# A change to a kernel

A Trainium2 kernel in Tile for eight cores. Each change is traced through the code before it is run; then its result is given, and at the end why.

## The inputs

From the reference program:

~~~python
kernel_name = 'mk_seq_postln_d1_jaxref_r4_942cfd'
~~~

The reference program's inputs, by name, type and shape, before any split over the cores:

~~~text
L0_attn_x: bfloat16 [4, 2048, 256]
L0_attn_sin: bfloat16 [1369, 16]
L0_attn_cos: bfloat16 [1369, 16]
L0_attn_w_qkv: bfloat16 [256, 768]
L0_attn_b_qkv: bfloat16 [768]
L0_attn_w_proj: bfloat16 [256, 256]
L0_attn_b_proj: bfloat16 [256]
L0_ffn_w_gate: bfloat16 [704, 256]
L0_ffn_w_up: bfloat16 [704, 256]
L0_ffn_w_down: bfloat16 [256, 704]
~~~

## The kernel

This version passes the check below.

~~~python
import concourse.bass as bass
import concourse.tile as tile
from concourse import mybir
from concourse.masks import make_identity
F32 = mybir.dt.float32
BF16 = mybir.dt.bfloat16
I32 = mybir.dt.int32
ALU = mybir.AluOpType
ACTF = mybir.ActivationFunctionType
AX = mybir.AxisListType
N_TOK, C, H, DH = 2048, 256, 16, 16
N_ROPE = 1369
PREFIX = N_TOK - N_ROPE
OWN = N_TOK // 2
INTER = 704
GROUP = [list(range(8))]
ALL = ("core_a", "core_b", "hbm")
def input_shard_spec():
    return {
        "L0_attn_x": (("core_a", "core_b"), None, None),
        "L0_ffn_w_gate": (ALL, None),
        "L0_ffn_w_up": (ALL, None),
        "L0_ffn_w_down": (ALL, None),
    }
def kernel(tc, ins, outs):
    nc = tc.nc
    x = ins["L0_attn_x"]
    cos, sin = ins["L0_attn_cos"], ins["L0_attn_sin"]
    w_qkv, b_qkv = ins["L0_attn_w_qkv"], ins["L0_attn_b_qkv"]
    w_proj, b_proj = ins["L0_attn_w_proj"], ins["L0_attn_b_proj"]
    w_gate, w_up, w_down = ins["L0_ffn_w_gate"], ins["L0_ffn_w_up"], ins["L0_ffn_w_down"]
    out = outs[0]
    V, S, G, T, SY = nc.vector, nc.scalar, nc.gpsimd, nc.tensor, nc.sync
    from contextlib import ExitStack
    with ExitStack() as es:
        pool = lambda **k: es.enter_context(tc.tile_pool(**k))
        cst = pool(name="cst", bufs=1)
        dram = pool(name="dram", bufs=1, space=bass.MemoryType.DRAM)
        wk = pool(name="wk", bufs=3)
        pP = pool(name="pP", bufs=12)
        psS = es.enter_context(tc.psum_pool(name="psS", bufs=3))
        psO = es.enter_context(tc.psum_pool(name="psO", bufs=1))
        psM = es.enter_context(tc.psum_pool(name="psM", bufs=1))
        pid = SY.partition_id()
        half = pid % 2
        vpid = V.partition_id()
        vhalf = vpid % 2
        es.enter_context(tc.manual_schedule())
        csn = cst.tile([128, 2, 16, DH], BF16, name="csn")
        p0, j0 = PREFIX // 16, PREFIX % 16
        for i in range(2):
            V.memset(csn[0 : p0 + 1, i], 1.0 - i)
        xn = cst.tile([128, 16, C], BF16, name="xn")
        xv = x[0, :, :].rearrange("(p j) c -> p j c", j=16)
        wqkv = cst.tile([128, 2, 3 * C], BF16, name="wqkv")
        wv_ = w_qkv[:, :].rearrange("(c p) n -> p c n", p=128)
        bqkv = cst.tile([1, 3 * C], BF16, name="bqkv")
        bv_bc = cst.tile([128, C], BF16, name="bv_bc")
        bp_bc = cst.tile([128, C], BF16, name="bp_bc")
        wp = cst.tile([128, 2, C], BF16, name="wp")
        wgu = cst.tile([88, 2, C], BF16, name="wgu")
        wd = cst.tile([32, INTER], BF16, name="wd")
        for i, src in ((0, cos), (1, sin)):
            S.dma_start(
                out=csn[p0 + 1 : 128, i],
                in_=src[16 - j0 : N_ROPE, :].rearrange("(p j) d -> p j d", j=16),
            )
        for i, src in ((0, cos), (1, sin)):
            S.dma_start(out=csn[p0 : p0 + 1, i, j0:16, :], in_=src[0 : 16 - j0, :].unsqueeze(0))
        S.dma_start(out=wqkv[:, :, 0 : 2 * C], in_=wv_[:, :, 0 : 2 * C])
        for q in range(4):
            hf = half if q < 2 else (1 - half)
            SY.dma_start(
                out=xn[:, q * 4 : q * 4 + 4, :],
                in_=xv[:, bass.ds(hf * 8 + (q % 2) * 4, 4), :],
            )
            if q == 0:
                SY.dma_start(out=bqkv[:], in_=b_qkv[:].unsqueeze(0))
        S.dma_start(out=wqkv[:, :, 2 * C : 3 * C], in_=wv_[:, :, 2 * C : 3 * C])
        SY.dma_start(out=bv_bc[:], in_=b_qkv[2 * C : 3 * C].partition_broadcast(128))
        SY.dma_start(out=bp_bc[:], in_=b_proj[:].partition_broadcast(128))
        SY.dma_start(out=wp[:], in_=w_proj[:, :].rearrange("(c p) n -> p c n", p=128))
        SY.dma_start(out=wgu[:, 0, :], in_=w_gate[:, :])
        SY.dma_start(out=wgu[:, 1, :], in_=w_up[:, :])
        SY.dma_start(out=wd[:], in_=w_down[:, :])
        ident = cst.tile([128, 128], BF16, name="ident")
        make_identity(nc, ident[:])
        identf = cst.tile([128, 128], F32, name="identf")
        one1 = cst.tile([1, 1], BF16, name="one1")
        G.memset(one1[:], 1.0)
        warm = cst.tile([1, 1], F32, name="warm")
        S.activation(warm[:], one1[:], ACTF.Exp)
        mhalf = cst.tile([128, 8], F32, name="mhalf")
        xT = [cst.tile([128, 2, 512], BF16, name=f"xT{i}") for i in range(4)]
        Tt = [cst.tile([128, 512], BF16, name=f"Tt{i}") for i in range(4)]
        KT = [[cst.tile([128, 512], BF16, name=f"KT{h}_{i}") for i in range(4)] for h in range(4)]
        QT = [[cst.tile([128, 512], BF16, name=f"QT{h}_{i}") for i in range(2)] for h in range(4)]
        vA = [cst.tile([128, 4, H, 32], BF16, name=f"vA{i}") for i in range(4)]
        tn = [cst.tile([128, 4, 4, 2, DH], BF16, name=f"tn{i}") for i in range(4)]
        bx = cst.tile([128, 8, C], F32, name="bx")
        bias_row = cst.tile([1, 2, H, 32], BF16, name="bias_row")
        wQK = [cst.tile([128, 2, H, 32], BF16, name=f"wqk{i}") for i in range(2)]
        bqk = cst.tile([128, 8], F32, name="bqk")
        def spread(eng, dst, src):
            eng.tensor_copy(dst[..., 0:16], src)
            eng.tensor_scalar(out=dst[..., 16:24], in0=src[..., 8:16], scalar1=-1.0, scalar2=0.0, op0=ALU.mult, op1=ALU.add)
            eng.tensor_copy(dst[..., 24:32], src[..., 0:8])
        for i in range(2):
            b_ = bqkv[:, i * C : (i + 1) * C].rearrange("p (h d) -> p h d", d=DH)
            d_ = bias_row[:, i]
            G.tensor_copy(d_[:, :, 0:16], b_)
            G.tensor_scalar(out=d_[:, :, 16:24], in0=b_[:, :, 8:16], scalar1=-1.0, scalar2=0.0, op0=ALU.mult, op1=ALU.add)
            G.tensor_copy(d_[:, :, 24:32], b_[:, :, 0:8])
        G.tensor_copy(identf[:], ident[:])
        G.memset(mhalf[:], -0.5)
        for k in range(4):
            G.memset(vA[k][:, :, :, 16:32], 0.0)
            G.memset(vA[k][:, :, :, 16:17], 1.0)
        def w_prep(i, hs):
            for c in range(2):
                src = wqkv[:, c, i * C : (i + 1) * C].rearrange("p (h d) -> p h d", d=DH)[:, hs]
                d_ = wQK[i][:, c, hs]
                V.tensor_copy(d_[:, :, 0:16], src)
                V.tensor_scalar(out=d_[:, :, 16:24], in0=src[:, :, 8:16], scalar1=-1.0, scalar2=None, op0=ALU.mult)
                V.tensor_copy(d_[:, :, 24:32], src[:, :, 0:8])
        dup = cst.tile([128, 4, 2, DH], BF16, name="dup")
        idv = ident[:].rearrange("p (g e d) -> p g e d", g=4, e=2)
        for e in range(2):
            V.tensor_tensor(out=dup[:, :, e, :], in0=idv[:, :, 0, :], in1=idv[:, :, 1, :], op=ALU.add)
        def psum(slot, shape, dt, name):
            if slot == "S":
                return psS.tile(shape, dt, name=name, tag="S")
            return psM.tile(shape, dt, name=name, tag="M")
        def tn_build(pc):
            hf = vhalf if pc < 2 else (1 - vhalf)
            for i in range(2):
                V.tensor_copy(
                    tn[pc][:, :, :, i, :],
                    csn[:, i, bass.ds(hf * 8 + (pc % 2) * 4, 4), :].unsqueeze(2).to_broadcast([128, 4, 4, DH]),
                )
        def do_T(pc, eng, slot="S"):
            ps = psum(slot, [128, 4, 128], BF16, "tps")
            for j in range(4):
                T.transpose(ps[:, j, :], tn[pc][:, j].rearrange("p g i d -> p (g i d)"), ident[:])
            f = S.copy if eng == "S" else V.tensor_copy
            f(Tt[pc][:], ps[:].rearrange("p j t -> p (j t)"))
        def do_xT(pc, eng, slot="S"):
            ps = psum(slot, [128, 2, 4, 128], BF16, "xps")
            for j in range(4):
                for c in range(2):
                    T.transpose(ps[:, c, j, :], xn[:, pc * 4 + j, c * 128 : c * 128 + 128], ident[:])
            f = S.copy if eng == "S" else V.tensor_copy
            f(xT[pc][:], ps[:].rearrange("p c j t -> p c (j t)"))
        def qk_mm(i, hg, pc, slot):
            ps = psum(slot, [128, 512], F32, "qkps")
            for c in range(2):
                T.matmul(
                    ps[:], lhsT=wQK[i][:, c, hg * 4 : hg * 4 + 4, :].rearrange("p h e -> p (h e)"),
                    rhs=xT[pc][:, c, :], start=(c == 0), stop=(c == 1),
                )
            return ps
        def do_K(hg, pc, slot="M"):
            k_evac(hg, pc, qk_mm(1, hg, pc, slot))
        def k_evac(hg, pc, ps):
            V.scalar_tensor_tensor(
                out=KT[hg][pc][:], in0=ps[:], scalar=bqk[:, 4 + hg : 5 + hg], in1=Tt[pc][:], op0=ALU.add, op1=ALU.mult
            )
        def gen_Q(hg, pc, slot="M", eng="V"):
            yield ("M", 0)
            ps = qk_mm(0, hg, pc, slot)
            yield ("E", us(512))
            qq = wk.tile([128, 512], BF16, name="qq", tag="qq")
            V.scalar_tensor_tensor(
                out=qq[:], in0=ps[:], scalar=bqk[:, hg : hg + 1], in1=Tt[pc][:], op0=ALU.add, op1=ALU.mult
            )
            yield ("M", 0)
            ps2 = psum(slot, [128, 512], F32, "qdps")
            T.matmul(ps2[:], lhsT=dup[:].rearrange("p g e d -> p (g e d)"), rhs=qq[:], start=True, stop=True)
            yield ("E", us(512))
            (S.copy if eng == "S" else V.tensor_copy)(QT[hg][pc][:], ps2[:])
        def do_TX(pc):
            ps0 = psM.tile([128, 512], BF16, name="tps", tag="M")
            ps1 = psO.tile([128, 1024], BF16, name="xps", tag="O")
            for j in range(4):
                T.transpose(ps0[:, j * 128 : j * 128 + 128], tn[pc][:, j].rearrange("p g i d -> p (g i d)"), ident[:])
            for j in range(4):
                for c in range(2):
                    o = (c * 4 + j) * 128
                    T.transpose(ps1[:, o : o + 128], xn[:, pc * 4 + j, c * 128 : c * 128 + 128], ident[:])
            V.tensor_copy(Tt[pc][:], ps0[:])
            V.tensor_copy(xT[pc][:], ps1[:].rearrange("p (c t) -> p c t", c=2))
        def do_V4(pc):
            ps = psS.tile([128, 4, C], F32, name="vps", tag="S")
            for j in range(4):
                for c in range(2):
                    T.matmul(
                        ps[:, j], lhsT=xT[pc][:, c, j * 128 : j * 128 + 128],
                        rhs=wqkv[:, c, 2 * C : 3 * C], start=(c == 0), stop=(c == 1),
                    )
            V.tensor_tensor(
                out=vA[pc][:, :, :, 0:16], in0=ps[:].rearrange("p j (h d) -> p j h d", d=DH),
                in1=bv_bc[:].rearrange("p (h d) -> p h d", d=DH).unsqueeze(1).to_broadcast([128, 4, H, DH]), op=ALU.add,
            )
        us = lambda n: (70 + n) / 960.0
        def gen_quant(src, dst, P, nb, tg, half_scale=False, over=False):
            n = nb * 16
            yield ("D", us(n) + 0.4)
            am = wk.tile([P, nb], F32, name="am" + tg, tag="am" + tg)
            sc = wk.tile([P, nb], F32, name="sc" + tg, tag="sc" + tg)
            rc = wk.tile([P, nb], F32, name="rc" + tg, tag="rc" + tg)
            v = src if over else wk.tile([P, nb, 16], F32, name="v" + tg, tag="v" + tg)[:]
            m = wk.tile([P, nb, 16], F32, name="m" + tg, tag="m" + tg)
            bc = lambda t: t[:].unsqueeze(2).to_broadcast([P, nb, 16])
            V.tensor_reduce(out=am[:], in_=src, axis=AX.X, op=ALU.max, apply_absolute_value=True)
            V.tensor_scalar(out=sc[:], in0=am[:], scalar1=(1.0 / 6.0) * (1 + 4e-7), scalar2=1e-12, op0=ALU.mult, op1=ALU.max)
            V.reciprocal(rc[:], sc[:])
            yield ("D", us(n))
            V.tensor_tensor(out=v, in0=src, in1=bc(rc), op=ALU.mult)
            yield ("D", us(n / 2))
            V.tensor_scalar(out=m[:].bitcast(I32), in0=v.bitcast(I32), scalar1=0x7F800000, scalar2=None, op0=ALU.bitwise_and)
            yield ("D", us(n / 2))
            V.tensor_scalar(out=m[:], in0=m[:], scalar1=1.0, scalar2=1.5 * 2.0**22, op0=ALU.max, op1=ALU.mult)
            yield ("D", us(n))
            V.tensor_tensor(out=v, in0=v, in1=m[:], op=ALU.add)
            yield ("D", us(n))
            V.tensor_tensor(out=v, in0=v, in1=m[:], op=ALU.subtract)
            yield ("D", us(n))
            V.scalar_tensor_tensor(out=dst, in0=v, scalar=0.5 if half_scale else 1.0, in1=bc(sc), op0=ALU.mult, op1=ALU.mult)
        blk = lambda ap: ap.rearrange("p (b e) -> p b e", e=16)
        mine = cst.tile([128, 544], BF16, name="mine")
        every = cst.tile([128, 8, 544], BF16, name="every")
        DB = [(0, 128), (128, 256), (256, 352), (352, 480), (480, 608), (608, 704)]
        def gen_weights():
            gq = cst.tile([88, 2, C], BF16, name="gq")
            dq = cst.tile([32, INTER], BF16, name="dq")
            for i in range(2):
                yield from gen_quant(blk(wgu[:, i, :]), blk(gq[:, i, :]), 88, 16, "x", half_scale=(i == 1))
            wdf = wk.tile([32, INTER], F32, name="h", tag="h")
            G.tensor_copy(wdf[:], wd[:])
            yield from gen_quant(blk(wdf[:]), blk(dq[:]), 32, 44, "h", over=True)
            yield ("M", 0)
            ps = psM.tile([128, 544], BF16, name="wps", tag="M")
            for i in range(2):
                for c in range(2):
                    T.transpose(ps[:, (i * 2 + c) * 88 : (i * 2 + c + 1) * 88], gq[:, i, c * 128 : c * 128 + 128], ident[0:88, 0:88])
            for c, (a, b) in enumerate(DB):
                T.transpose(ps[0 : b - a, 352 + c * 32 : 384 + c * 32], dq[:, a:b], ident[0:32, 0:32])
            yield ("E", 1.2)
            V.memset(mine[96:128, :], 0.0)
            V.tensor_copy(mine[:, 0:352], ps[:, 0:352])
            for c, (a, b) in enumerate(DB):
                V.tensor_copy(mine[0 : b - a, 352 + c * 32 : 384 + c * 32], ps[0 : b - a, 352 + c * 32 : 384 + c * 32])
            with tc.collective(replica_groups=GROUP, shared_outs=[every[:]], sems=1) as cc:
                (recv,) = cc.sems
                cc.remote_dma_broadcast_einops(every[:], mine[:], remote_sem=recv, repeat="R p f -> S p R f")
                cc.wait_inc(recv, 16, acquire=[every[:]])
        CH = [(0, 256), (256, 256), (512, 128), (640, 128), (768, 128), (896, 128)]
        order = [(0, 0), (1, 0), (0, 1), (0, 2), (0, 3), (1, 1), (1, 2), (1, 3)] + [(ci, hg) for ci in (2, 3, 4, 5) for hg in range(4)]
        steps = []
        for n, (ci, hg) in enumerate(order):
            q0, Q = CH[ci]
            KS = 512 // Q
            for ktg in range(16 // KS):
                for pr in range(2):
                    steps.append((ci, q0, Q, hg, ktg * KS, KS, pr))
        NP = len(steps) // 2
        rsum = cst.tile([128, OWN // 128, H], F32, name="rsum")
        sts, Ps, ops, onat = {}, {}, {}, {}
        def emit_S(i):
            if i >= len(steps):
                return
            ci, q0, Q, hg, kt0, KS, pr = steps[i]
            for b in act + list(bg):
                if isinstance(b, Bg) and b.next and b.key in ((hg, "K"), (hg, "Q", q0 // 512)):
                    flush_m()
                    b.run()
            s = psS.tile([128, 2, 512], F32, name="sT", tag="S")
            qc = q0 % 512
            for k in range(KS):
                for gi in range(2):
                    r = 32 * (2 * pr + gi)
                    kt = kt0 + k
                    T.matmul(
                        s[:, gi, k * Q : (k + 1) * Q],
                        lhsT=KT[hg][kt // 4][r : r + 32, (kt % 4) * 128 : (kt % 4) * 128 + 128],
                        rhs=QT[hg][q0 // 512][r : r + 32, qc : qc + Q], start=True, stop=True,
                    )
            sts[i] = s
        def emit_E(i):
            p = pP.tile([128, 2, 512], BF16, name="pT", tag="P")
            S.activation(p[:], sts.pop(i)[:], ACTF.Exp, scale=0.25)
            Ps[i] = p
        def emit_PV(g):
            ci, q0, Q, hg, kt0, KS, _ = steps[2 * g]
            if kt0 == 0:
                if "oT" not in ops:
                    ops["oT"] = psO.tile([128, 2, 256], F32, name="oT", tag="O")
                ops[ci, hg] = ops["oT"][:, order.index((ci, hg)) % 2]
            o = ops[ci, hg]
            for k in range(KS):
                for pr in range(2):
                    p = Ps[2 * g + pr]
                    for gi in range(2):
                        h4 = 2 * pr + gi
                        kt = kt0 + k
                        T.matmul(
                            o[32 * h4 : 32 * h4 + 32, 0:Q], lhsT=vA[kt // 4][:, kt % 4, hg * 4 + h4, :],
                            rhs=p[:, gi, k * Q : (k + 1) * Q], start=(kt == 0), stop=(kt == 15),
                        )
            del Ps[2 * g], Ps[2 * g + 1]
            return kt0 + KS == 16
        def mtile(shape, dt, name):
            if tail_mode:
                return psS.tile(shape, dt, name=name, tag="S")
            return psM.tile(shape, dt, name=name, tag="M")
        def gen_finish_hg(ci, hg):
            q0, Q = CH[ci]
            nt = Q // 128
            o = ops.pop((ci, hg))
            if hg == 0:
                onat[ci] = wk.tile([128, nt, C], BF16, name="onat", tag="onat", bufs=4)
            yield ("D", us(Q))
            osb = wk.tile([128, Q], F32, name="osb", tag="osb")
            V.tensor_copy(osb[:], o[:, 0:Q])
            yield ("M", 0)
            ps = mtile([128, nt, 4, 32], F32, "onps")
            for t in range(nt):
                T.transpose(ps[:, t].rearrange("p g e -> p (g e)"), osb[:, t * 128 : t * 128 + 128], identf[:])
            yield ("E", 0.5)
            rc = rsum[:, q0 // 128 : q0 // 128 + nt, hg * 4 : hg * 4 + 4]
            V.reciprocal(rc, ps[:, :, :, 16])
            V.tensor_tensor(
                out=onat[ci][:, :, hg * 64 : hg * 64 + 64].rearrange("p t (g d) -> p t g d", d=DH),
                in0=ps[:, :, :, 0:16], in1=rc.unsqueeze(3).to_broadcast([128, nt, 4, DH]), op=ALU.mult,
            )
        tail_mode = []
        obs, left = {}, {}
        def gen_ln(src, dst, tg):
            yield ("D", us(256) + 0.3)
            st6 = wk.tile([128, 6], F32, name="st6" + tg, tag="st6" + tg)
            mv = wk.tile([128, 2], F32, name="mv" + tg, tag="mv" + tg)
            rs = wk.tile([128, 1], F32, name="rs" + tg, tag="rs" + tg)
            V.bn_stats(st6[:], src)
            V.bn_aggr(mv[:], st6[:])
            V.tensor_scalar(out=rs[:], in0=mv[:, 1:2], scalar1=1e-5, scalar2=None, op0=ALU.add)
            G.tensor_tensor(out=rs[:], in0=rs[:], in1=mhalf[:, 0:1], op=ALU.pow)
            yield ("L", 0.9)
            yield ("D", us(256))
            V.tensor_scalar(out=dst, in0=src, scalar1=mv[:, 0:1], scalar2=rs[:], op0=ALU.subtract, op1=ALU.mult)
        def send_out(ci):
            q0, Q = CH[ci]
            nt, j = Q // 128, q0 // 128
            every_o = wk.tile([128, 8, nt, C], BF16, name="every_o", tag="every_o", bufs=2)
            with tc.collective(replica_groups=GROUP, shared_outs=[every_o[:]], sems=1) as cc:
                (recv,) = cc.sems
                cc.remote_dma_broadcast_einops(
                    every_o[:].rearrange("p r t c -> p r (t c)"), obs[ci][:].rearrange("p t c -> p (t c)"),
                    remote_sem=recv, repeat="R p f -> S p R f",
                )
                cc.wait_inc(recv, 16, acquire=[every_o[:]])
            dst = out[:, :, :].rearrange("b (p h j) c -> p b h j c", h=2, p=128)
            last = ci == len(CH) - 1
            for r in range(8):
                e = S if last and r % 2 else SY
                e.dma_start(out=dst[:, r // 2, r % 2, j : j + nt, :], in_=every_o[:, r])
        def gen_ffn(ci, t, later, split=None):
            q0, Q = CH[ci]
            nt, j = Q // 128, q0 // 128 + t
            if t == 0:
                obs[ci] = wk.tile([128, nt, C], BF16, name="ob", tag="ob", bufs=3)
                left[ci] = nt
            yield ("M", 0)
            on = onat[ci]
            ps = mtile([128, 2, 128], BF16, "otps")
            for c in range(2):
                T.transpose(ps[:, c, :], on[:, t, c * 128 : c * 128 + 128], ident[:])
            yield ("E", us(128))
            oTb = wk.tile([128, 2, 128], BF16, name="oTb", tag="oTb")
            V.tensor_copy(oTb[:], ps[:])
            yield ("M", 0)
            yp = mtile([128, C], F32, "yp")
            for c in range(2):
                T.matmul(yp[:], lhsT=oTb[:, c, :], rhs=wp[:, c, :], start=(c == 0), stop=(c == 1))
            yield ("E", us(256))
            y = wk.tile([128, C], F32, name="y", tag="y")
            V.tensor_tensor(out=y[:], in0=yp[:], in1=bx[:, j, :], op=ALU.add)
            x1 = wk.tile([128, C], F32, name="x1", tag="x1")
            yield from gen_ln(y[:], x1[:], "a")
            xq = wk.tile([128, C], BF16, name="xq", tag="xq")
            yield from gen_quant(blk(x1[:]), blk(xq[:]), 128, 16, "x")
            yield ("M", 0)
            ps = mtile([128, 2, 128], BF16, "xqps")
            for c in range(2):
                T.transpose(ps[:, c, :], xq[:, c * 128 : c * 128 + 128], ident[:])
            yield ("E", us(128))
            xqT = wk.tile([128, 2, 128], BF16, name="xqT", tag="xqT")
            V.tensor_copy(xqT[:], ps[:])
            h = wk.tile([128, INTER], F32, name="h", tag="h")
            hq = wk.tile([128, INTER], BF16, name="hq", tag="hq")
            hqT = wk.tile([128, 6, 128], BF16, name="hqT", tag="hqT")
            if split is not None:
                y2 = psM.tile([128, C], F32, name="y2", tag="M")
                for s in range(2):
                    split(gen_half(s, xqT, h, hq, hqT, y2))
            for s in range(2 if split is None else 0):
                yield ("G", 2 * us(352))
                gu = psS.tile([128, 2, 512], F32, name="gu", tag="S")
                for i in range(2):
                    for c in range(2):
                        o = (i * 2 + c) * 88
                        T.matmul(
                            gu[:, i, 0:352], lhsT=xqT[:, c, :], rhs=every[:, 4 * s : 4 * s + 4, o : o + 88],
                            start=(c == 0), stop=(c == 1),
                        )
                def fin(gu=gu, s=s):
                    th = wk.tile([128, 352], F32, name="th", tag="th")
                    S.activation(th[:], gu[:, 0, 0:352], ACTF.Tanh, scale=0.5)
                    def rest():
                        V.scalar_tensor_tensor(
                            out=th[:], in0=th[:], scalar=1.0, in1=gu[:, 0, 0:352], op0=ALU.add, op1=ALU.mult
                        )
                        V.tensor_tensor(out=h[:, s * 352 : s * 352 + 352], in0=th[:], in1=gu[:, 1, 0:352], op=ALU.mult)
                    return rest
                later(fin)
            yield ("W", 0)
            if split is None:
                yield from gen_down(h, hq, hqT)
                yield ("M", 0)
                y2 = mtile([128, C], F32, "y2")
                for c in range(6):
                    mm_down(y2, hqT, c)
                yield ("E", us(256))
            else:
                yield ("D", us(256))
            z = wk.tile([128, C], F32, name="z", tag="y")
            V.tensor_tensor(out=z[:], in0=y2[:], in1=x1[:], op=ALU.add)
            yield from gen_ln(z[:], obs[ci][:, t], "b")
            left[ci] -= 1
            if left[ci] == 0:
                send_out(ci)
        def mm_down(y2, hqT, c):
            a, b = DB[c]
            T.matmul(
                y2[:].rearrange("p (r n) -> p r n", r=8), lhsT=hqT[0 : b - a, c, :],
                rhs=every[0 : b - a, :, 352 + c * 32 : 384 + c * 32], start=(c == 0), stop=(c == 5),
            )
        def gen_half(s, xqT, h, hq, hqT, y2):
            n = 352
            yield ("G", 0.9)
            gu = psS.tile([128, 2, 512], F32, name="gu", tag="S")
            for i in range(2):
                for c in range(2):
                    o = (i * 2 + c) * 88
                    T.matmul(
                        gu[:, i, 0:n], lhsT=xqT[:, c, :], rhs=every[:, 4 * s : 4 * s + 4, o : o + 88],
                        start=(c == 0), stop=(c == 1),
                    )
            yield ("A", 0.35)
            th = wk.tile([128, n], F32, name="th", tag="th")
            S.activation(th[:], gu[:, 0, 0:n], ACTF.Tanh, scale=0.5)
            yield ("D", us(n))
            V.scalar_tensor_tensor(out=th[:], in0=th[:], scalar=1.0, in1=gu[:, 0, 0:n], op0=ALU.add, op1=ALU.mult)
            yield ("R", us(n))
            hv = h[:, s * n : s * n + n]
            V.tensor_tensor(out=hv, in0=th[:], in1=gu[:, 1, 0:n], op=ALU.mult)
            hb = blk(hv)
            am = wk.tile([128, 22], F32, name="amt", tag="amt", bufs=2)
            rc = wk.tile([128, 22], F32, name="rct", tag="rct", bufs=2)
            m = wk.tile([128, n], F32, name="mt", tag="mt", bufs=2)
            bc = lambda t_: t_[:].unsqueeze(2).to_broadcast([128, 22, 16])
            yield ("D", us(n))
            V.tensor_reduce(out=am[:], in_=hb, axis=AX.X, op=ALU.max, apply_absolute_value=True)
            yield ("D", 0.09)
            V.tensor_scalar(out=am[:], in0=am[:], scalar1=(1.0 / 6.0) * (1 + 4e-7), scalar2=1e-12, op0=ALU.mult, op1=ALU.max)
            yield ("D", 0.2)
            V.reciprocal(rc[:], am[:])
            yield ("D", us(n))
            V.tensor_tensor(out=hb, in0=hb, in1=bc(rc), op=ALU.mult)
            yield ("A", 0.35)
            S.activation(m[:], hv, ACTF.Abs, scale=2.0**22)
            yield ("D", us(n))
            V.scalar_tensor_tensor(out=hv, in0=m[:], scalar=1.5 * 2.0**22, in1=hv, op0=ALU.max, op1=ALU.add)
            yield ("D", us(n))
            V.scalar_tensor_tensor(out=hv, in0=m[:], scalar=1.5 * 2.0**22, in1=hv, op0=ALU.max, op1=ALU.subtract)
            yield ("D", us(n))
            V.scalar_tensor_tensor(
                out=blk(hq[:, s * n : s * n + n]), in0=hb, scalar=-1.0, in1=bc(am), op0=ALU.mult, op1=ALU.mult
            )
            yield ("M", 0.35)
            ps = mtile([128, 3, 128], BF16, "hqps")
            for c in range(3):
                a, b = DB[3 * s + c]
                T.transpose(ps[0 : b - a, c, :], hq[:, a:b], ident[:])
            yield ("E", us(256))
            V.tensor_copy(hqT[:, 3 * s : 3 * s + 2, :], ps[:, 0:2, :])
            S.copy(hqT[0:96, 3 * s + 2, :], ps[0:96, 2, :])
            yield ("P", 0.65)
            for c in range(3):
                mm_down(y2, hqT, 3 * s + c)
        def gen_down(h, hq, hqT):
            yield from gen_quant(blk(h[:]), blk(hq[:]), 128, 44, "h", over=True)
            yield ("M", 0)
            ps = mtile([128, 6, 128], BF16, "hqps")
            for c, (a, b) in enumerate(DB):
                T.transpose(ps[0 : b - a, c, :], hq[:, a:b], ident[:])
            yield ("E", us(384))
            for c in (0, 3):
                V.tensor_copy(hqT[:, c : c + 2, :], ps[:, c : c + 2, :])
                V.tensor_copy(hqT[0:96, c + 2, :], ps[0:96, c + 2, :])
        from collections import deque
        clk = {"act": 0.0, "dve": 0.0, "m": 0.0}
        bg = deque()
        pri, act = [], []
        class Bg:
            def __init__(self, make, key=None):
                self.key = key
                self.wait = 0
                self.ready = 0.0
                self.after = None
                self.gen = make(self)
                self.step()
            def step(self):
                self.next = next(self.gen, None)
            def run(self):
                while self.next:
                    self.step()
        def flush_m(extra=()):
            for b in list(pri) + list(act) + list(extra):
                while b.next and b.next[0] == "E":
                    b.next = next(b.gen, None)
            clk["m"] = 0.0
        tn_build(0)
        def tx_half(e):
            ps0 = psM.tile([128, 256], BF16, name="tps", tag="M")
            ps = psS.tile([128, 512], BF16, name="xps", tag="S")
            for j in range(2):
                T.transpose(
                    ps0[:, j * 128 : j * 128 + 128], tn[0][:, 2 * e + j].rearrange("p g i d -> p (g i d)"), ident[:]
                )
            for j in range(2):
                for c in range(2):
                    o = (c * 2 + j) * 128
                    T.transpose(ps[:, o : o + 128], xn[:, 2 * e + j, c * 128 : c * 128 + 128], ident[:])
            S.copy(Tt[0][:, e * 256 : e * 256 + 256], ps0[:])
            V.tensor_copy(xT[0][:, :, e * 256 : e * 256 + 256], ps[:].rearrange("p (c t) -> p c t", c=2))
        def qk_half(i, e, ps):
            for c in range(2):
                T.matmul(
                    ps, lhsT=wQK[i][:, c, 0:4, :].rearrange("p h e -> p (h e)"),
                    rhs=xT[0][:, c, e * 256 : e * 256 + 256], start=(c == 0), stop=(c == 1),
                )
        def rope_half(i, e, ps):
            sl = slice(e * 256, e * 256 + 256)
            dst = KT[0][0][:, sl] if i else wk.tile([128, 512], BF16, name="qq", tag="qq")[:, 0:256]
            V.scalar_tensor_tensor(
                out=dst, in0=ps, scalar=bqk[:, 4 * i : 4 * i + 1], in1=Tt[0][:, sl], op0=ALU.add, op1=ALU.mult
            )
            return dst
        def dup_half(e, qq, f):
            ps = psM.tile([128, 256], F32, name="qdps", tag="M")
            T.matmul(ps[:], lhsT=dup[:].rearrange("p g e d -> p (g e d)"), rhs=qq, start=True, stop=True)
            f(QT[0][0][:, e * 256 : e * 256 + 256], ps[:])
        tx_half(0)
        w_prep(0, slice(0, 4))
        w_prep(1, slice(0, 4))
        ps = psS.tile([128, 2, 512], F32, name="qkh", tag="S")
        qk_half(0, 0, ps[:, 0, 0:256])
        qk_half(1, 0, ps[:, 1, 0:256])
        bps = psO.tile([128, 8], F32, name="bps", tag="O")
        for i in range(2):
            for hg in range(4):
                T.matmul(
                    bps[:, i * 4 + hg : i * 4 + hg + 1],
                    lhsT=bias_row[:, i, hg * 4 : hg * 4 + 4, :].rearrange("p h e -> p (h e)"),
                    rhs=one1[:], start=True, stop=True,
                )
        V.tensor_copy(bqk[:], bps[:])
        qq0 = rope_half(0, 0, ps[:, 0, 0:256])
        rope_half(1, 0, ps[:, 1, 0:256])
        tx_half(1)
        dup_half(0, qq0, S.copy)
        tn_build(1)
        emit_S(0)
        ps = psS.tile([128, 2, 512], F32, name="qkh", tag="S")
        qk_half(1, 1, ps[:, 0, 0:256])
        rope_half(1, 1, ps[:, 0, 0:256])
        emit_S(1)
        do_TX(1)
        emit_S(2)
        emit_S(3)
        do_K(0, 1, "M")
        tn_build(2)
        def more_weights():
            w_prep(0, slice(4, 16))
            w_prep(1, slice(4, 16))
        def second_q():
            ps = psM.tile([128, 256], F32, name="qkh2", tag="M")
            qk_half(0, 1, ps[:])
            dup_half(1, rope_half(0, 1, ps[:]), V.tensor_copy)
        early = {
            0: [(1.3, lambda: do_TX(2))], 1: [(0.75, lambda: do_K(0, 2)), (1.0, lambda: tn_build(3))],
            2: [(1.3, lambda: do_TX(3))], 4: [(1.3, lambda: (more_weights(), second_q()))], 3: [(0.75, lambda: do_K(0, 3)), (1.2, lambda: do_V4(0))],
            5: [(1.2, lambda: do_V4(1))], 7: [(1.2, lambda: do_V4(2))], 9: [(1.2, lambda: do_V4(3))],
        }
        def gen_K(hg):
            for pc in range(4):
                yield ("M", 0)
                ps = qk_mm(1, hg, pc, "M")
                yield ("E", us(512))
                k_evac(hg, pc, ps)
        def gen_misc():
            yield ("D", 0)
            for j in range(8):
                G.tensor_tensor(out=bx[:, j, :], in0=xn[:, j, :], in1=bp_bc[:], op=ALU.add)
        gperiod = 0
        todo_T = deque()
        def later_for(b):
            def later(fn):
                b.wait += 1
                def f():
                    rest = fn()
                    def r():
                        rest()
                        b.ready = clk["dve"] + 0.15
                        b.wait -= 1
                    return r
                todo_T.append((gperiod + 2, f))
            return later
        for hg in range(1, 4):
            bg.append(Bg(lambda b, hg=hg: gen_Q(hg, 0), (hg, "Q", 0)))
            bg.append(Bg(lambda b, hg=hg: gen_K(hg), (hg, "K")))
        bg.append(lambda b: gen_misc())
        bg.append(lambda b: gen_weights())
        for hg in range(4):
            bg.append(Bg(lambda b, hg=hg: gen_Q(hg, 1), (hg, "Q", 1)))
        def on_pv(g):
            ci, q0, Q, hg, _, _, _ = steps[2 * g]
            pri.append(Bg(lambda b: gen_finish_hg(ci, hg)))
            if hg == 3:
                for t in range(Q // 128):
                    bg.append((lambda b, t=t: gen_ffn(ci, t, later_for(b)), pri[-1]))
        LAG = 4
        pv_next = 0
        def spend(b, cost, at):
            clk["dve"] = max(clk["dve"], at) + cost
            b.ready = clk["dve"] + 0.13
        def pe_pieces(at, g, kinds, margin):
            g_used = 0
            for b in pri + act:
                while b.next and b.next[0] in kinds and b.ready + margin <= at:
                    if b.next[0] == "M":
                        if clk["m"] > at:
                            break
                        b.ready = at + 0.5
                        clk["m"] = 1e9
                    else:
                        if g_used or g + 2 >= NP:
                            break
                        g_used += 1
                    b.step()
            return g_used
        def background(g, now, end, lim):
            while len(act) < 3 and bg:
                e = bg[0]
                if isinstance(e, tuple):
                    if e[1].next:
                        break
                    e = e[0]
                bg.popleft()
                act.append(e if isinstance(e, Bg) else Bg(e))
            while True:
                at = max(clk["dve"], now)
                best = None
                for b in pri + act:
                    while b.next and (b.next[0] == "L" or b.next[0] == "W" and not b.wait):
                        b.ready += b.next[1]
                        b.step()
                    if b.next and b.next[0] in "DE" and (best is None or max(b.ready, at) < max(best.ready, at)):
                        best = b
                if best is None or at > lim or best.ready > at + 0.8:
                    break
                kind, cost = best.next
                spend(best, cost, max(at, best.ready))
                if kind == "E":
                    clk["m"] = best.ready
                best.step()
            pe_pieces(end, g, "MG", 0.2)
            pri[:] = [b for b in pri if b.next]
            act[:] = [b for b in act if b.next]
        for g in range(NP):
            gperiod = g
            last = g == NP - 1
            now = clk["act"]
            emit_E(2 * g)
            fins = []
            while todo_T and todo_T[0][0] <= g:
                fins.append(todo_T.popleft()[1]())
                clk["act"] += 0.344
            emit_E(2 * g + 1)
            end = clk["act"] = clk["act"] + 1.81
            if g:
                emit_S(2 * g + 3)
            if g >= 4:
                pe_pieces(now + 0.9, g, "M", 0.4)
            emit_S(2 * g + 4)
            lag = max(1, LAG - max(0, g - 12) // 2)
            while pv_next <= g - lag:
                if emit_PV(pv_next):
                    on_pv(pv_next)
                pv_next += 1
            for cost, fn in early.pop(g, []):
                flush_m()
                fn()
                clk["dve"] = max(clk["dve"], end) + cost
            if 4 <= g and not last:
                background(g, now, end, now + 0.9 if fins else end - 0.2)
            for fn in fins:
                clk["dve"] = max(clk["dve"], now + 1.5) + 2 * us(352)
                fn()
        while pv_next < NP:
            if emit_PV(pv_next):
                on_pv(pv_next)
            pv_next += 1
        while todo_T:
            todo_T.popleft()[1]()()
        def drain(pending):
            while any(b.next for b in pending):
                for b in pending:
                    if b.next:
                        if b.next[0] == "M":
                            flush_m(pending)
                        b.step()
                        while todo_T:
                            todo_T.popleft()[1]()()
        flag = cst.tile([128, 16], F32, name="flag")
        flags = cst.tile([128, 8, 16], F32, name="flags")
        fbit = cst.tile([1, 1], I32, name="fbit")
        ones = cst.tile([128, 128], F32, name="ones")
        def gen_flag():
            ok = wk.tile([128, OWN // 128 * H], F32, name="ok", tag="ok", bufs=1)
            ok2 = wk.tile([128, 1], F32, name="ok2", tag="ok2", bufs=1)
            r_ = rsum[:].rearrange("p t h -> p (t h)")
            yield ("D", 0.5)
            G.memset(ones[:], 1.0)
            V.tensor_scalar(out=ok[:], in0=r_, scalar1=1e-20, scalar2=None, op0=ALU.is_ge)
            V.scalar_tensor_tensor(out=ok[:], in0=r_, scalar=1e20, in1=ok[:], op0=ALU.is_le, op1=ALU.mult)
            V.tensor_reduce(out=ok2[:], in_=ok[:], axis=AX.X, op=ALU.min)
            V.tensor_scalar(out=ok2[:], in0=ok2[:], scalar1=-1.0, scalar2=1.0, op0=ALU.mult, op1=ALU.add)
            yield ("M", 0)
            ps = mtile([128, 1], F32, "fps")
            T.matmul(ps[:], lhsT=ones[:], rhs=ok2[:], start=True, stop=True)
            yield ("E", 0.2)
            V.tensor_copy(flag[:], ps[:].to_broadcast([128, 16]))
            with tc.collective(replica_groups=GROUP, shared_outs=[flags[:]], sems=1) as cc:
                (recv,) = cc.sems
                cc.remote_dma_broadcast_einops(flags[:], flag[:], remote_sem=recv, repeat="R p f -> S p R f")
                cc.wait_inc(recv, 16, acquire=[flags[:]])
            yield ("D", 0.2)
            fm = wk.tile([1, 1], F32, name="fm", tag="fm", bufs=1)
            V.tensor_reduce(out=fm[:], in_=flags[0:1].rearrange("p r f -> p (r f)"), axis=AX.X, op=ALU.max)
            V.tensor_scalar(out=fbit[:], in0=fm[:], scalar1=1.0, scalar2=0.0, op0=ALU.min, op1=ALU.max)
        def last_pieces(gens):
            tail_mode.append(True)
            eng = {"D": 0.0, "P": 0.0, "A": 0.0}
            on = {"D": "D", "E": "D", "R": "D", "M": "P", "G": "P", "P": "P", "A": "A", "W": "D", "L": "D"}
            held = set()
            for b in gens:
                b.ready = 0.0
            while any(b.next for b in gens):
                best = None
                for i, b in enumerate(gens):
                    if not b.next:
                        continue
                    kind, cost = b.next
                    if kind == "L":
                        b.ready += cost
                        b.step()
                        break
                    if kind == "W":
                        if b.wait:
                            continue
                        b.step()
                        break
                    if kind in "MG" and len(held) >= 3:
                        continue
                    if kind == "P" and b.after is not None and b.after.next:
                        continue
                    start = max(b.ready, eng[on[kind]])
                    if best is None or start < best[0] - 1e-9:
                        best = (start, b, kind, cost)
                else:
                    start, b, kind, cost = best
                    if kind in "MG":
                        held.add(b)
                        cost = cost or 0.4
                    elif kind in "ER":
                        held.discard(b)
                    eng[on[kind]] = start + cost
                    b.ready = start + cost + (0.13 if on[kind] == "D" else 0.25)
                    b.step()
                    while todo_T:
                        rest = todo_T.popleft()[1]()
                        def fin(rest=rest, b=b):
                            yield ("R", 0.9)
                            rest()
                        f = Bg(lambda _: fin())
                        f.ready = b.ready + 0.5
                        held.discard(b)
                        held.add(f)
                        gens.append(f)
            tail_mode.clear()
        tail = []
        def split_for(b):
            def split(g):
                def counted():
                    yield from g
                    b.wait -= 1
                b.wait += 1
                k = Bg(lambda _: counted())
                k.ready = b.ready
                k.after = tail[-1] if b.wait == 2 else None
                tail.append(k)
            return split
        def start(e):
            return Bg(e[0] if isinstance(e, tuple) else e)
        flush_m()
        rest_ = act + [start(e) for e in list(bg)[:-1]]
        for b in pri:
            b.run()
        lt = Bg(lambda b: gen_ffn(len(CH) - 1, 0, later_for(b), split_for(b)))
        tail += [lt] + rest_ + [Bg(lambda b: gen_flag())]
        last_pieces(tail)
        redo = nc.values_load(fbit[0:1, 0:1], min_val=0, max_val=1)
        with tc.If(redo > 0):
            def scores(t, hd):
                hg, r = hd // 4, 32 * (hd % 4)
                halves = []
                for k2 in range(2):
                    s = psS.tile([128, 2, 512], F32, name="sN", tag="S")
                    for k in range(2):
                        T.matmul(
                            s[:, k], lhsT=QT[hg][t // 4][r : r + 32, (t % 4) * 128 : (t % 4) * 128 + 128],
                            rhs=KT[hg][2 * k2 + k][r : r + 32, :], start=True, stop=True,
                        )
                    halves.append(s)
                return halves
            for t in range(OWN // 128):
                for hd in range(H):
                    ss = scores(t, hd)
                    mx = wk.tile([128, 2], F32, name="mx", tag="mxs", bufs=1)
                    nm = wk.tile([128, 1], F32, name="nm", tag="nms", bufs=1)
                    for k2 in range(2):
                        V.tensor_reduce(
                            out=mx[:, k2 : k2 + 1], in_=ss[k2][:].rearrange("p a b -> p (a b)"), axis=AX.X, op=ALU.max
                        )
                    V.tensor_reduce(out=nm[:], in_=mx[:], axis=AX.X, op=ALU.max)
                    V.tensor_scalar(out=nm[:], in0=nm[:], scalar1=-0.25, scalar2=None, op0=ALU.mult)
                    o = ops["oT"][:, 0, 0:32]
                    for k2 in range(2):
                        p = pP.tile([128, 8, 128], BF16, name="pN", tag="P")
                        S.activation(p[:].rearrange("p a b -> p (a b)"), ss[k2][:].rearrange("p a b -> p (a b)"), ACTF.Exp, bias=nm[:], scale=0.25)
                        ps = psM.tile([128, 8, 128], BF16, name="ptps", tag="M")
                        for k in range(8):
                            T.transpose(ps[:, k], p[:, k], ident[:])
                        pt = pP.tile([128, 8, 128], BF16, name="pTs", tag="P")
                        V.tensor_copy(pt[:], ps[:])
                        for k in range(8):
                            kt = 8 * k2 + k
                            T.matmul(
                                o, lhsT=pt[:, k], rhs=vA[kt // 4][:, kt % 4, hd, :], start=(kt == 0), stop=(kt == 15)
                            )
                    V.reciprocal(nm[:], o[:, 16:17])
                    V.tensor_scalar(
                        out=xT[t // 4][:].rearrange("p c f -> p (c f)").rearrange("p (t c) -> p t c", c=C)[:, t % 4, hd * DH : hd * DH + DH],
                        in0=o[:, 0:16], scalar1=nm[:], scalar2=None, op0=ALU.mult,
                    )
            for ci, (q0, Q) in enumerate(CH):
                for t in range(Q // 128):
                    onat[ci] = xT[q0 // 512][:].rearrange("p c f -> p (c f)").rearrange("p (t c) -> p t c", c=C)[:, q0 % 512 // 128 :, :]
                    drain([Bg(lambda b: gen_ffn(ci, t, later_for(b)))])
~~~

## The check

Each version is built for the chip and then run in the instruction-level simulator with its race detector on. The run must end, and the outputs must be finite and agree with the reference within bounds. A version can fail by a data race, a semaphore race, a deadlock, NaN or inf, wrong values, a read of memory that it has not written, or a refusal by the build. The simulator fills memory that was never written with NaN and refuses most reads of bytes that still belong to an earlier tile. Tile gives a tile its slot at its first write; tiles of one tag take their slots in the order in which the code first writes them, while other ready work may be reordered; a deadlock over slots is found when the kernel is built.

## Change 1, to the kernel above

~~~diff
--- before.py
+++ after.py
@@ -37,7 +37,7 @@
         cst = pool(name="cst", bufs=1)
         dram = pool(name="dram", bufs=1, space=bass.MemoryType.DRAM)
         wk = pool(name="wk", bufs=3)
-        pP = pool(name="pP", bufs=12)
+        pP = pool(name="pP", bufs=16)
         psS = es.enter_context(tc.psum_pool(name="psS", bufs=3))
         psO = es.enter_context(tc.psum_pool(name="psO", bufs=1))
         psM = es.enter_context(tc.psum_pool(name="psM", bufs=1))
@@ -350,7 +350,7 @@
         def send_out(ci):
             q0, Q = CH[ci]
             nt, j = Q // 128, q0 // 128
-            every_o = wk.tile([128, 8, nt, C], BF16, name="every_o", tag="every_o", bufs=2)
+            every_o = wk.tile([128, 8, nt, C], BF16, name="every_o", tag="every_o", bufs=1)
             with tc.collective(replica_groups=GROUP, shared_outs=[every_o[:]], sems=1) as cc:
                 (recv,) = cc.sems
                 cc.remote_dma_broadcast_einops(
@@ -563,9 +563,6 @@
         tx_half(0)
         w_prep(0, slice(0, 4))
         w_prep(1, slice(0, 4))
-        ps = psS.tile([128, 2, 512], F32, name="qkh", tag="S")
-        qk_half(0, 0, ps[:, 0, 0:256])
-        qk_half(1, 0, ps[:, 1, 0:256])
         bps = psO.tile([128, 8], F32, name="bps", tag="O")
         for i in range(2):
             for hg in range(4):
@@ -575,6 +572,9 @@
                     rhs=one1[:], start=True, stop=True,
                 )
         V.tensor_copy(bqk[:], bps[:])
+        ps = psS.tile([128, 2, 512], F32, name="qkh", tag="S")
+        qk_half(0, 0, ps[:, 0, 0:256])
+        qk_half(1, 0, ps[:, 1, 0:256])
         qq0 = rope_half(0, 0, ps[:, 0, 0:256])
         rope_half(1, 0, ps[:, 1, 0:256])
         tx_half(1)
@@ -598,9 +598,15 @@
             qk_half(0, 1, ps[:])
             dup_half(1, rope_half(0, 1, ps[:]), V.tensor_copy)
         early = {
-            0: [(1.3, lambda: do_TX(2))], 1: [(0.75, lambda: do_K(0, 2)), (1.0, lambda: tn_build(3))],
-            2: [(1.3, lambda: do_TX(3))], 4: [(1.3, lambda: (more_weights(), second_q()))], 3: [(0.75, lambda: do_K(0, 3)), (1.2, lambda: do_V4(0))],
-            5: [(1.2, lambda: do_V4(1))], 7: [(1.2, lambda: do_V4(2))], 9: [(1.2, lambda: do_V4(3))],
+            0: [(1.3, lambda: do_TX(2))],
+            1: [(0.75, lambda: do_K(0, 2)), (1.0, lambda: tn_build(3))],
+            2: [(1.3, lambda: do_TX(3))],
+            3: [(0.75, lambda: do_K(0, 3))],
+            5: [(1.2, lambda: do_V4(0))],
+            4: [(1.3, lambda: (more_weights(), second_q()))],
+            7: [(1.2, lambda: do_V4(1))],
+            9: [(1.2, lambda: do_V4(2))],
+            11: [(1.2, lambda: do_V4(3))],
         }
         def gen_K(hg):
             for pc in range(4):
@@ -639,7 +645,7 @@
             if hg == 3:
                 for t in range(Q // 128):
                     bg.append((lambda b, t=t: gen_ffn(ci, t, later_for(b)), pri[-1]))
-        LAG = 4
+        LAG = 6
         pv_next = 0
         def spend(b, cost, at):
             clk["dve"] = max(clk["dve"], at) + cost
@@ -700,10 +706,10 @@
             end = clk["act"] = clk["act"] + 1.81
             if g:
                 emit_S(2 * g + 3)
-            if g >= 4:
+            if g >= 9:
                 pe_pieces(now + 0.9, g, "M", 0.4)
             emit_S(2 * g + 4)
-            lag = max(1, LAG - max(0, g - 12) // 2)
+            lag = max(1, LAG - max(0, g - 13) // 2)
             while pv_next <= g - lag:
                 if emit_PV(pv_next):
                     on_pv(pv_next)
@@ -712,7 +718,7 @@
                 flush_m()
                 fn()
                 clk["dve"] = max(clk["dve"], end) + cost
-            if 4 <= g and not last:
+            if 9 <= g and not last:
                 background(g, now, end, now + 0.9 if fins else end - 0.2)
             for fn in fins:
                 clk["dve"] = max(clk["dve"], now + 1.5) + 2 * us(352)
~~~

### Trace

1. Hunks, in order:
   - Pool `pP` goes from 12 to 16 slots (tag "P", 2 KiB each per partition).
   - `every_o` goes from 2 slots to 1 (the landing buffer of the output broadcast).
   - The first `qkh` tile (psS, tag "S") and its two `qk_half` calls move below the `bps` matmuls and the `bqk` copy.
   - `do_V4(0..3)` moves from g = 3, 5, 7, 9 to g = 5, 7, 9, 11.
   - `LAG` goes from 4 to 6.
   - Both background gates go from g >= 4 to g >= 9.
   - The lag decay starts after 13 instead of 12.

2. Space. A `pT` tile is 2*512*2 = 2048 bytes, so four more slots add 8192. The largest `every_o` is 8*2*256*2 = 8192 bytes, and one slot goes. The net change is exactly 0 bytes. PSUM tags and slot counts are untouched.

3. Do 16 P slots hold lag 6? In trip g, `emit_E(2*g)` and `emit_E(2*g + 1)` come before the PV loop. When PV(g-6) is emitted, groups g-6..g are live: 7 groups, 14 tiles. Tile 2g reuses the slot of tile 2g-16, which is group g-8, and PV(g-8) was emitted at trip g-2. At g = 8, E(16) needs PV(0), emitted at g = 6. At g = 11, E(22) needs PV(3), emitted at g = 9. From g = 23 the lag is 6 - 10//2 = 1 and fewer tiles live. No Exp waits on a PV written after it.

4. Is each `vA` written before its PV? PV runs ahead of `early` within a trip, so a V4 must sit in a strictly earlier trip. In the first order entry KS = 2, so PV(0),(1) read vA[0], PV(2),(3) vA[1], PV(4),(5) vA[2] and PV(6),(7) vA[3].
   - PV(0) is at g = 6; V4(0) is at 5.
   - PV(2) is at g = 8; V4(1) is at 7.
   - PV(4) is at g = 10; V4(2) is at 9.
   - PV(6) is at g = 12, where lag is still 6; V4(3) is at 11.

   Each write precedes its read by one trip. The ones column and zeros come from the G memsets before the loop. `xT[2]` and `xT[3]` come from `do_TX` at g = 0 and 2.

5. Can a V4 hang on a psS slot? When `early` runs, S(2g+2), S(2g+3) and S(2g+4) hold all three slots. V4's first matmul on PE waits for E(2g+2), which comes later on ACT. E(2g+2) needs S(2g+2), already ahead on PE, and a P slot. At g = 11, E(24) reuses tile 8's slot, group 4, and PV(4) is on PE from g = 10. At g = 5 and 7 no P slot is reused; at g = 9, E(20) needs PV(2), from g = 8. ACT can therefore reach the Exp without PE passing V4, and no cycle forms.

6. The moved `qkh`. DVE order is now `w_prep`, `bqk` copy, `rope_half`; PE order is `bps` matmuls, then `qk_half`. The `bps` matmuls need `bias_row` and `one1` from G, which wait for the `bqkv` load and no DVE result of this block. The copy waits on `bps` only. `qk_half` needs wQK and xT[0] from `tx_half(0)`, still earlier. Tag "S" order stays xps, qkh, xps. `bps` still precedes the `do_TX(1)` tile on tag "O". No cycle.

7. Tag "O", one slot: `oT` is first written at PV(0), now g = 6, after the `do_TX(3)` tile of g = 2, which is drained by V copies in that trip. `oT` follows it cleanly.

8. Could `oT` be overwritten before its evacuation is issued? Entry n and n+2 share a half. PV(7) ends entry 0 at g = 13. Lags: 6 at g = 14 (PV 8), 5 at 15 and 16 (PV to 11), 4 at 17 and 18 (PV to 14), 3 at 19 (PV to 16). PV(16) starts at g = 19. The finish generator sits in `pri` from g = 13 with ready 0, so it wins ties in `background`, and six trips are available for its copy. From g = 23 the cadence has lag 1. A group's start clears bits over the bank, but the other half's group is already complete, so its data stays; the Trainium skill's PSUM page says the clear affects bits, not data.

9. Late background: is anything read before it is made? Score inputs for hg >= 1 are guarded in `emit_S`: a key match calls `flush_m()` and `b.run()`. S(32), entry (0,1), is emitted at g = 14 and forces K and Q of group 1; `more_weights` ran at g = 4. Entry (1,0) starts at S(16), g = 6, after `second_q` at g = 4. Groups 2 and 3 are forced at g = 22 and 30.

10. `every` and `bx` carry no such guard. The first `gen_ffn` is queued after PV(39), at g = 40, behind `gen_misc`, `gen_weights` and four Q generators. K and Q of groups 1 to 3 are 18 DVE evacuations of about 0.6 us; weights cost about 12 us. At 1.81 us a trip from g = 9, that work fits by the mid thirties. The ffn must then pass transposes, layer norm and quantisation before its "G" piece reads `every`. The margin shrinks by at most five trips. By the end of 128 trips no `Bg` object is left in `bg` for `start(e)` to mishandle.

11. `qq` has three slots. `act` holds at most three generators, so at most three `qq` are open, and a forced run consumes one already counted.

12. `every_o` with one slot: can a peer's broadcast land while the eight output DMAs still read the previous one? The new tile takes the slot only after the release of the old one, which depends on all its accessors, those DMAs included. The buffer is named in `shared_outs`, and a collective sends ready signals that peers wait for, so a remote write follows the local release. Could this hang? The DMAs of chunk ci wait on `recv` of chunk ci. Every core issues chunks in the same order, so ci+1 waits backwards only. The skill's rule that completion needs the full semaphore count is what the release wait carries. The last chunk's split over S and SY adds no cycle.

13. Weighing. Space balances, P slots suffice, and V4 leads its PV by one trip each time. The riskiest new access is the remote write into the single `every_o` slot; it is closed by `shared_outs=[every_o[:]]` with the slot release. Second is the unguarded `every` read after the later background start, with several trips in hand. The forecast is that the version passes.

Verdict before the run: it passes the check (chance of passing: 83 in 100).

### Result

The version passed the check.

## Why change 1 passed

A near version read memory that it had not written, or went out of bounds:

~~~text
concourse.bass_interp.WorkerFailure: Worker process crashed during simulation: 1 (exit code 1), 2 (exit code 1), 3 (exit code 1), 4 (exit code 1), 5 (exit code 1), 6 (exit code 1), 7 (exit code 1), 8 (exit code 1)
Worker 1 raised RuntimeError: Attempt to read data for sbuf tensor QT0_0_183 (id: 44) accessed memory that's uninitialized
(The other workers' errors are in this exception's `raised`, and on stderr.)
~~~

From that version to this one:

~~~diff
--- before.py
+++ after.py
@@ -604,5 +604,5 @@
             3: [(0.75, lambda: do_K(0, 3))],
             5: [(1.2, lambda: do_V4(0))],
-            6: [(1.3, lambda: (more_weights(), second_q()))],
+            4: [(1.3, lambda: (more_weights(), second_q()))],
             7: [(1.2, lambda: do_V4(1))],
             9: [(1.2, lambda: do_V4(2))],
~~~

The place most easily broken is the second half of `QT[0][0]`. Only `dup_half(1, ...)` inside `second_q()` writes columns 256 to 511. Entry (1,0) has `q0` = 256, so its scores read them. Entry (0,0) has 16 steps, so entry (1,0) begins at S(16). `emit_S(2 * g + 4)` emits S(16) in trip 6, before that trip's `early` calls. With key `4`, the write is issued two trips earlier, and Tile makes the score matmuls wait for it.

The near version used key `6`. There S(16) is issued first, and the write comes later in the same trip, so no earlier write exists to wait for. The message names `QT0_0` as read while uninitialized. It does not name the instruction; by the code, S(16) is the only read of columns 256 to 511 issued before that write. The forced run in `emit_S` gives no help: it matches queued `Bg` objects keyed by head group, and the `(hg, "Q", 0)` keys exist only for head groups 1 to 3.

The deciding order is read from the code, and the rule is Tile's: a read waits only for a write issued before it. The message confirms the failure otherwise. The V4 moves hold likewise: each `do_V4` is one trip before its first PV.

On a chip. No chip run of this version is shown, and a pass in the simulator leaves that open.

The trace in hindsight. Step 9 decided it: S(16) at g = 6, after `second_q` at g = 4. Step 5 is false: "At g = 5 and 7 no P slot is reused". At g = 7 the Exp waited for is E(16), which reuses tile 0's slot; PV(0), on PE at g = 6, keeps it safe. Step 11 gives no reason for "a forced run consumes one already counted": the guard scans `act + list(bg)` and would also run a queued generator outside the three. For head groups 1 to 3 the claim holds because `bg` is emptied in order, so each forced generator is in `act` by g = 14, 22 and 30. Step 10 rested on clock estimates for `every`; the pass settles that doubt and the one-slot `every_o` for the simulator.

To carry over. When deferred work is rekeyed in a trip schedule, find the trip that issues the first read of its output, and check whether that trip issues the read before the deferred call.
